# A change to a kernel

A Trainium2 kernel in Tile for eight cores. Each change is traced through the code before it is run; then its result is given, and at the end why.

## The inputs

From the reference program:

~~~python
kernel_name = 'mk_seq_postln_d1_jaxref_r4_e854fa'
~~~

The reference program's inputs, by name, type and shape, before any split over the cores:

~~~text
L0_attn_hidden_states: bfloat16 [2, 2048, 256]
L0_attn_Wq: bfloat16 [256, 256]
L0_attn_bq: bfloat16 [256]
L0_attn_Wk: bfloat16 [256, 256]
L0_attn_bk: bfloat16 [256]
L0_attn_Wv: bfloat16 [256, 256]
L0_attn_bv: bfloat16 [256]
L0_ffn_W_r: bfloat16 [256, 256]
L0_ffn_W_k: bfloat16 [256, 256]
L0_ffn_W_v: bfloat16 [256, 256]
L0_ffn_mu_r: bfloat16 [256]
L0_ffn_mu_k: bfloat16 [256]
~~~

## The kernel

This version passes the check below.

~~~python
import contextlib
import numpy as np
import ml_dtypes
import concourse.bass as bass
import concourse.tile as tile
from concourse import mybir
BF = mybir.dt.bfloat16
F32 = mybir.dt.float32
ACT = mybir.ActivationFunctionType
ALU = mybir.AluOpType
NEED = 608
LO, HI = 1e-30, 1e25
GROUPS = [list(range(8))]
S = 2048
D = 256
def input_shard_spec():
    return {"L0_attn_hidden_states": ("core_a", None, None)}
def _rope():
    inv = np.power(np.float32(10000.0), np.float32(-2.0) * np.arange(8, dtype=np.float32) / np.float32(16.0))
    ang = np.arange(S, dtype=np.float32)[:, None] * inv[None, :].astype(np.float32)
    cos, sin = np.repeat(np.cos(ang), 2, axis=1).T, np.repeat(np.sin(ang), 2, axis=1).T
    sgn = np.where(np.arange(16) % 2 == 0, -1.0, 1.0)[:, None]
    slot = np.concatenate([cos, sin * sgn], axis=0)
    return np.tile(slot, (4, 1)).astype(np.float32)
def _tables():
    tab = _rope()
    tabe = np.stack([tab[:, (512 * c - 1) % S] for c in range(4)])[:, :, None]
    mask = np.ones((4, 1, 1), np.float32)
    mask[0] = 0.0
    m = np.arange(128)
    ident = np.eye(128, dtype=np.float32)
    dup = ((m[:, None] // 32 == m[None, :] // 32) & (m[:, None] % 16 == m[None, :] % 16)).astype(np.float32)
    perm = np.zeros((128, 128), np.float32)
    for a in range(4):
        for e in range(16):
            perm[16 * a + e, 32 * a + e] = 1.0
            perm[16 * a + (e ^ 1), 32 * a + 16 + e] = 1.0
    return tab, tabe, mask, np.concatenate([ident, dup, perm], axis=1)
def kernel(tc, ins, outs):
    nc = tc.nc
    x = ins["L0_attn_hidden_states"]
    out = outs[0]
    bf = ml_dtypes.bfloat16
    tab_np, tabe_np, mask_np, const_np = _tables()
    tab_d = nc.inline_tensor(tab_np.astype(bf), name="ropetab")
    tabe_d = nc.inline_tensor(tabe_np.astype(bf), name="ropeext")
    mask_d = nc.inline_tensor(mask_np, name="maskx")
    const_d = nc.inline_tensor(const_np.astype(bf), name="constm")
    PE, AC, DV = mybir.EngineType.PE, mybir.EngineType.Activation, mybir.EngineType.DVE
    with contextlib.ExitStack() as st:
        cp = st.enter_context(tc.sbuf_pool(name="cp", bufs=1))
        pp = st.enter_context(tc.sbuf_pool(name="pp", bufs=16))
        wk = st.enter_context(tc.sbuf_pool(name="wk", bufs=2))
        ps_sc = st.enter_context(tc.psum_pool(name="ps_sc", bufs=2))
        ps_av = st.enter_context(tc.psum_pool(name="ps_av", bufs=1))
        ps_mi = st.enter_context(tc.psum_pool(name="ps_mi", bufs=1))
        pid = nc.sync.partition_id()
        xs = [cp.tile([128, 4, D], BF, name=f"xs{s}") for s in range(4)]
        tab = [cp.tile([128, 512], BF, name=f"tab{s}") for s in range(4)]
        wq = cp.tile([128, 2, D], BF, name="wq")
        wkk = cp.tile([128, 2, D], BF, name="wkk")
        wv = cp.tile([128, 2, D], BF, name="wv")
        const = cp.tile([128, 384], BF, name="const")
        brow = [cp.tile([64, 4], BF, name=f"brow{i}") for i in range(2)]
        tabe = cp.tile([128, 1], BF, name="tabe")
        maskx = cp.tile([1, 1], F32, name="maskx")
        xe = cp.tile([1, D], BF, name="xe")
        bvb = cp.tile([128, D], BF, name="bvb")
        mu = cp.tile([128, 2, 2], BF, name="mu")
        wf = {n: cp.tile([128, 2, D], BF, name=n) for n in ("W_r", "W_k", "W_v")}
        off0 = nc.sync.snap((pid % 4) * 512)
        nc.scalar.dma_start(out=const[:], in_=const_d[:, :])
        nc.scalar.dma_start(out=wq[:], in_=ins["L0_attn_Wq"].rearrange("(h p) d -> p h d", p=128))
        nc.scalar.dma_start(out=wkk[:], in_=ins["L0_attn_Wk"].rearrange("(h p) d -> p h d", p=128))
        nc.gpsimd.dma_start(out=brow[0][:], in_=ins["L0_attn_bq"].rearrange("(g p) -> p g", p=64))
        nc.gpsimd.dma_start(out=brow[1][:], in_=ins["L0_attn_bk"].rearrange("(g p) -> p g", p=64))
        nc.scalar.preload_act_table_set("natural_log_exp_and_others")
        nc.sync.dma_start(out=xs[0][:, 3, :], in_=x[0][bass.ds(off0 + 384, 128), :])
        nc.sync.dma_start(out=tab[0][:], in_=tab_d[:, bass.ds(off0, 512)])
        nc.sync.dma_start(
            out=xs[0][:, 0:3, :], in_=x[0][bass.ds(off0, 384), :].rearrange("(t p) d -> p t d", p=128)
        )
        offs = [off0] + [nc.sync.snap(((pid + s) % 4) * 512) for s in range(1, 4)]
        c4 = nc.sync.snap(pid % 4)
        def load_slab(s):
            nc.sync.dma_start(
                out=xs[s][:], in_=x[0][bass.ds(offs[s], 512), :].rearrange("(t p) d -> p t d", p=128)
            )
            nc.sync.dma_start(out=tab[s][:], in_=tab_d[:, bass.ds(offs[s], 512)])
        load_slab(1)
        nc.sync.dma_start(out=wv[:], in_=ins["L0_attn_Wv"].rearrange("(h p) d -> p h d", p=128))
        load_slab(2)
        load_slab(3)
        nc.sync.dma_start(out=xe[:], in_=x[0][bass.ds(offs[3] + 511, 1), :])
        nc.sync.dma_start(out=tabe[:], in_=tabe_d[bass.ds(c4, 1), :, :].rearrange("o p f -> (o p) f"))
        nc.sync.dma_start(out=maskx[:], in_=mask_d[bass.ds(c4, 1), :, :].rearrange("o p f -> (o p) f"))
        ident = const[:, 0:128]
        dup = const[:, 128:256]
        perm = const[0:64, 256:384]
        eps = cp.tile([128, 1], F32, name="eps")
        dummy = cp.tile([128, 512], BF, name="dummy")
        vaug = cp.tile([128, 16, 16, 32], BF, name="vaug")
        wst = {n: cp.tile([128, 2, 4, 128], BF, name="wst" + n) for n in "kq"}
        bcol = cp.tile([128, 8], F32, name="bcol")
        xT = [cp.tile([128, 2, 512], BF, name=f"xT{s}") for s in range(4)]
        xeT = cp.tile([128, 2, 1], BF, name="xeT")
        KT = [[cp.tile([128, 512], BF, name=f"KT{g}{s}") for s in range(4)] for g in range(4)]
        Q = {
            "P": cp.tile([128, 4, 256], BF, name="QTP"),
            "Q": cp.tile([128, 4, 129], BF, name="QTQ"),
            "R": cp.tile([128, 4, 128], BF, name="QTR"),
        }
        xbv = cp.tile([128, 4, D], F32, name="xbv")
        xbve = cp.tile([1, D], F32, name="xbve")
        mv1 = cp.tile([128, 5, 2], F32, name="mv1")
        rds = cp.tile([128, 5, 16], F32, name="rds")
        fl = cp.tile([128, 2], BF, name="fl")
        efl = cp.tile([128, 8, 2], BF, name="efl")
        ones = cp.tile([128, 128], BF, name="ones")
        fits = [cp.tile([128, 80], BF, name=f"fits{i}") for i in range(2)]
        worst = cp.tile([128, 1], mybir.dt.int32, name="worst")
        mvb = cp.tile([128, 2], F32, name="mvb")
        rsb = cp.tile([128, 1], F32, name="rsb")
        rs1 = cp.tile([128, 5], F32, name="rs1")
        mv2 = cp.tile([128, 4, 2], F32, name="mv2")
        rs2 = cp.tile([128, 4], F32, name="rs2")
        def stack(src, dst, eng):
            eng.tensor_copy(out=dst[..., 0:16], in_=src)
            nd = len(src.shape)
            pat = "p a (i two) -> p a i two" if nd == 3 else "p b a (i two) -> p b a i two"
            s2 = src.rearrange(pat, two=2)
            d2 = dst[..., 16:32].rearrange(pat, two=2)
            eng.tensor_copy(out=d2[..., 0], in_=s2[..., 1])
            eng.tensor_copy(out=d2[..., 1], in_=s2[..., 0])
        def stack_w(n, w, eng, g0, g1):
            for h in range(2) if g1 - g0 > 1 else (slice(0, 2),):
                s = w[:, h, 64 * g0 : 64 * g1]
                d = wst[n][:, h, g0:g1, :]
                if isinstance(h, slice):
                    stack(
                        s.rearrange("p h (a e) -> p h a e", e=16),
                        d.rearrange("p h g (a e) -> p h (g a) e", e=32),
                        eng,
                    )
                else:
                    stack(
                        s.rearrange("p (a e) -> p a e", e=16), d.rearrange("p g (a e) -> p (g a) e", e=32), eng
                    )
        nc.gpsimd.memset(vaug[:, 0:4, :, 16:32], 1.0)
        nc.gpsimd.memset(vaug[:, 4:16, :, 16:32], 1.0)
        nc.gpsimd.memset(mv1[:], 1.0)
        nc.gpsimd.memset(rds[:], 1.0)
        nc.gpsimd.memset(fl[:], 0.0)
        nc.gpsimd.memset(ones[:], 1.0)
        stack_w("q", wq, nc.gpsimd, 1, 4)
        stack_w("k", wkk, nc.gpsimd, 1, 4)
        nc.gpsimd.dma_start(out=bvb[:], in_=ins["L0_attn_bv"][None, :].to_broadcast([128, D]))
        for i, n in enumerate(("mu_r", "mu_k")):
            nc.gpsimd.dma_start(out=mu[:, i, :], in_=ins["L0_ffn_" + n].rearrange("(h p) -> p h", p=128))
        for n in ("W_r", "W_k", "W_v"):
            nc.gpsimd.dma_start(out=wf[n][:], in_=ins["L0_ffn_" + n].rearrange("(h p) d -> p h d", p=128))
        for t in range(4):
            nc.gpsimd.tensor_add(out=xbv[:, t, :], in0=xs[0][:, t, :], in1=bvb[:])
        nc.gpsimd.tensor_add(out=xbve[:], in0=xe[:], in1=bvb[0:1, :])
        W = {"P": 256, "Q": 129, "R": 128}
        spare = [None]
        area, debt = [0], [0]
        def mi(shape, dt, name):
            if spare[0]:
                spare[0] *= -1
                if spare[0] > 0:
                    return ps_av.tile(shape, dt, tag="av", name=name)
            return ps_mi.tile(shape, dt, tag="mi", name=name)
        def warm(ps, n, w=512, start=True):
            for _ in range(n):
                nc.tensor.matmul(ps[:, 0:w], lhsT=dummy[:, 0:128], rhs=dummy[:, 0:w], start=start, stop=True)
        def transpose_slab(s):
            ps = mi([128, 2, 512], BF, "tps")
            area[0] += 1024
            for h in range(2):
                for t in range(4):
                    nc.tensor.transpose(
                        ps[:, h, 128 * t : 128 * t + 128], xs[s][:, t, h * 128 : (h + 1) * 128], ident
                    )
            nc.vector.tensor_copy(out=xT[s][:], in_=ps[:])
        def proj_k(g, s, lo, hi):
            ps = mi([128, hi - lo], F32, "kps")
            area[0] += 2 * (hi - lo)
            for h in range(2):
                nc.tensor.matmul(
                    ps[:], lhsT=wst["k"][:, h, g, :], rhs=xT[s][:, h, lo:hi], start=h == 0, stop=h == 1
                )
            nc.vector.scalar_tensor_tensor(
                out=KT[g][s][:, lo:hi],
                in0=ps[:],
                scalar=bcol[:, 4 + g : 5 + g],
                in1=tab[s][:, lo:hi],
                op0=ALU.add,
                op1=ALU.mult,
            )
        qtmp = {}
        def q_parts(blk, g):
            if blk == "P":
                return [(lambda h: xT[0][:, h, 0:256], tab[0][:, 0:256])]
            if blk == "Q":
                return [(lambda h: xT[0][:, h, 256:384], tab[0][:, 256:384]), (lambda h: xeT[:, h, :], tabe[:])]
            return [(lambda h: xT[0][:, h, 384:512], tab[0][:, 384:512])]
        def q1(blk, gs):
            n = W[blk]
            ps = mi([128, len(gs), n], F32, "qps")
            area[0] += 2 * len(gs) * n
            t = wk.tile([128, len(gs), n], BF, tag=f"qt{blk}{len(gs)}", name="qtmp", bufs=1)
            qtmp[blk, gs] = t
            for i, g in enumerate(gs):
                lo = 0
                for rhs, tb in q_parts(blk, g):
                    m = tb.shape[1]
                    for h in range(2):
                        nc.tensor.matmul(
                            ps[:, i, lo : lo + m], lhsT=wst["q"][:, h, g, :], rhs=rhs(h), start=h == 0, stop=h == 1
                        )
                    lo += m
            for i, g in enumerate(gs):
                lo = 0
                for rhs, tb in q_parts(blk, g):
                    m = tb.shape[1]
                    nc.vector.scalar_tensor_tensor(
                        out=t[:, i, lo : lo + m],
                        in0=ps[:, i, lo : lo + m],
                        scalar=bcol[:, g : g + 1],
                        in1=tb,
                        op0=ALU.add,
                        op1=ALU.mult,
                    )
                    lo += m
        def q2(blk, gs, eng=None):
            n = len(gs) * W[blk]
            ps = mi([128, n], F32, "qps2")
            area[0] += n
            nc.tensor.matmul(
                ps[:], lhsT=dup, rhs=qtmp[blk, gs][:].rearrange("p g n -> p (g n)"), start=True, stop=True
            )
            o = Q[blk][:, gs[0] : gs[-1] + 1, :].rearrange("p g n -> p (g n)")
            if eng is nc.scalar:
                nc.scalar.copy(out=o, in_=ps[:])
            else:
                nc.vector.tensor_copy(out=o, in_=ps[:])
        vdone = set()
        def proj_v(t2):
            ps = mi([128, 2, 256], F32, "vps")
            area[0] += 1024
            for i in range(2):
                s, t = divmod(2 * t2 + i, 4)
                for h in range(2):
                    nc.tensor.matmul(
                        ps[:, i, :],
                        lhsT=xT[s][:, h, t * 128 : t * 128 + 128],
                        rhs=wv[:, h, :],
                        start=h == 0,
                        stop=h == 1,
                    )
            nc.vector.tensor_copy(
                out=vaug[:, 2 * t2 : 2 * t2 + 2, :, 0:16], in_=ps[:].rearrange("p i (a e) -> p i a e", e=16)
            )
            vdone.update((2 * t2, 2 * t2 + 1))
        wT = {}
        def ffn_weights(n, i):
            ps = mi([128, 2, 256], BF, "wps")
            area[0] += 512
            for ch in range(2):
                for dh in range(2):
                    nc.tensor.transpose(
                        ps[:, ch, dh * 128 : dh * 128 + 128], wf[n][:, dh, ch * 128 : ch * 128 + 128], ident
                    )
            t = cp.tile([128, 2, 256], BF, name=n + "T")
            nc.vector.tensor_copy(out=t[:], in_=ps[:])
            if i is None:
                wT[n] = t
                return
            cur = cp.tile([128, 2, 256], BF, name=n + "cur")
            prv = cp.tile([128, 2, 256], BF, name=n + "prv")
            muf = cp.tile([128, 2], F32, name=n + "mu")
            muc = cp.tile([128, 2], F32, name=n + "muc")
            nc.gpsimd.tensor_copy(out=muf[:], in_=mu[:, i, :])
            nc.gpsimd.tensor_scalar(out=muc[:], in0=mu[:, i, :], scalar1=-1.0, scalar2=1.0, op0=ALU.mult, op1=ALU.add)
            for ch in range(2):
                for o, m in ((cur, muf), (prv, muc)):
                    nc.gpsimd.tensor_scalar(
                        out=o[:, ch, :], in0=t[:, ch, :], scalar1=m[:, ch : ch + 1], scalar2=None, op0=ALU.mult
                    )
            wT[n] = (cur, prv)
        ctxT = {}
        hh = {}
        x1s = {3: cp.tile([128, D], BF, name="x1b")}
        x1T = [cp.tile([128, 2, 129], BF, name=f"x1T{j}") for j in range(4)]
        def ln_var(dst, var):
            nc.scalar.activation(out=dst, in_=var, func=ACT.Ln, bias=eps[: dst.shape[0], :])
        def ln_rs(dst):
            nc.scalar.activation(out=dst, in_=dst, func=ACT.Exp, scale=-0.5)
        def pa_t(blk, parts):
            ps = mi([128, len(parts), 512], BF, "cps")
            area[0] += 512 * len(parts)
            for i, (lo, r, idx) in enumerate(parts):
                for g in range(4):
                    nc.tensor.transpose(
                        ps[:r, i, 128 * g : 128 * g + 128], ctxT[blk, g][:, lo : lo + r], ident
                    )
            for i, (lo, r, idx) in enumerate(parts):
                v = ps[:r, i, :].rearrange("p (a e) -> p a e", e=32)
                rd = rds[:, idx, :]
                nc.vector.reciprocal(out=rd[:r, :], in_=v[:, :, 16])
                t = wk.tile([128, 16, 16], F32, tag=f"hh{idx}", name=f"hh{idx}", bufs=1)
                hh[idx] = t
                nc.vector.tensor_tensor(
                    out=t[:r], in0=v[:, :, 0:16], in1=rd[:r, :].unsqueeze(2).to_broadcast([r, 16, 16]), op=ALU.mult
                )
        def pa_add(idx, r, resid, eng):
            h2 = hh[idx][:r].rearrange("p a e -> p (a e)")
            eng.tensor_tensor(out=h2, in0=h2, in1=resid, op=ALU.add)
        def pa_bn(idx, r):
            h2 = hh[idx][:r].rearrange("p a e -> p (a e)")
            bn = wk.tile([128, 6], F32, tag="bn", name="bn")
            nc.vector.bn_stats(out=bn[:r, :], in_=h2)
            nc.vector.bn_aggr(out=mv1[:r, idx, :], in_=bn[:r, :])
        def norm1(idx, r, eng):
            x1 = wk.tile([128, D], BF, tag=f"x1{idx}", name=f"x1{idx}", bufs=1)
            x1s[idx] = x1
            eng.tensor_scalar(
                out=x1[:r, :],
                in0=hh[idx][:r].rearrange("p a e -> p (a e)"),
                scalar1=mv1[:r, idx, 0:1],
                scalar2=rs1[:r, idx : idx + 1],
                op0=ALU.subtract,
                op1=ALU.mult,
            )
        def norm_ext():
            norm1(4, 1, nc.vector)
            x1 = x1s[4]
            nc.vector.tensor_scalar(out=x1[0:1, :], in0=x1[0:1, :], scalar1=maskx[:], scalar2=None, op0=ALU.mult)
        def px(j, ext=False):
            ps = mi([128, 2, 130], BF, "xps")
            area[0] += 256
            for h in range(2):
                c = slice(h * 128, h * 128 + 128)
                nc.tensor.transpose(ps[:, h, 0:128], x1s[j][:, c], ident)
                if ext:
                    nc.tensor.transpose(ps[:, h, 128:129], x1s[4][0:1, c], ident[0:1, 0:1])
            nc.vector.tensor_copy(out=x1T[j][:, :, 1:129], in_=ps[:, :, 0:128])
            if j < 3:
                nc.vector.tensor_copy(out=x1T[j + 1][:, :, 0:1], in_=ps[:, :, 127:128])
            if ext:
                nc.vector.tensor_copy(out=x1T[0][:, :, 0:1], in_=ps[:, :, 128:129])
        def mixed(j, n):
            xt = x1T[j]
            return [(wT[n][0], h, xt[:, h, 1:129]) for h in range(2)] + [
                (wT[n][1], h, xt[:, h, 0:128]) for h in range(2)
            ]
        pe_busy = [False]
        def r_mm(ps, j):
            for i, (w, h, a) in enumerate(mixed(j, "W_r")):
                nc.tensor.matmul(ps, lhsT=a, rhs=w[:, h, :], start=i == 0, stop=i == 3)
        def k_mm(ps, j):
            for dh in range(2):
                for i, (w, h, a) in enumerate(mixed(j, "W_k")):
                    nc.tensor.matmul(
                        ps[:, 128 * dh : 128 * dh + 128],
                        lhsT=w[:, h, dh * 128 : dh * 128 + 128],
                        rhs=a,
                        start=i == 0,
                        stop=i == 3,
                    )
        def v_mm(ps, ka):
            for h in range(2):
                nc.tensor.matmul(
                    ps, lhsT=ka[:, 128 * h : 128 * h + 128], rhs=wT["W_v"][:, h, :], start=h == 0, stop=h == 1
                )
        def add_bn(y, x1, mv, eng):
            eng.tensor_tensor(out=y, in0=y, in1=x1[:], op=ALU.add)
            bn = wk.tile([128, 6], F32, tag="bn", name="bn")
            return lambda: (nc.vector.bn_stats(out=bn[:], in_=y), nc.vector.bn_aggr(out=mv, in_=bn[:]))
        eR = [cp.tile([128, D], F32, name=f"eR{j}") for j in range(4)]
        kR = [cp.tile([128, D], BF, name=f"kR{j}") for j in range(4)]
        kA = [cp.tile([128, D], BF, name=f"kA{j}") for j in range(4)]
        yT = [cp.tile([128, D], F32, name=f"yT{j}") for j in range(4)]
        bank, bns = {}, {}
        def r_part(j):
            bank["r", j] = mi([128, D], F32, "rps")
            area[0] += 1024
            r_mm(bank["r", j][:], j)
        def r_exp(j):
            nc.scalar.activation(out=eR[j][:], in_=bank["r", j][:], func=ACT.Exp, scale=-1.0)
        def r_add(j):
            nc.vector.tensor_scalar(
                out=eR[j][:], in0=eR[j][:], scalar1=1e30, scalar2=1.0, op0=ALU.min, op1=ALU.add
            )
        def r_rec(j, i):
            e = eR[j][:, 128 * i : 128 * i + 128]
            nc.vector.reciprocal(out=e, in_=e)
        def k_part(j, eng):
            ps = mi([128, D], F32, "kps2")
            area[0] += 1024
            k_mm(ps, j)
            nc.vector.tensor_scalar(out=kR[j][:], in0=ps[:], scalar1=0.0, scalar2=None, op0=ALU.max)
            eng.tensor_tensor(out=kA[j][:], in0=kR[j][:], in1=kR[j][:], op=ALU.mult)
        def v_part(j, eng):
            ps = mi([128, D], F32, "vps2")
            area[0] += 512
            v_mm(ps[:], kA[j])
            nc.vector.tensor_tensor(out=yT[j][:], in0=ps[:], in1=eR[j][:], op=ALU.mult)
            bns[j] = add_bn(yT[j][:], x1s[j], mv2[:, j, :], eng)
        def y_bn(j):
            bns[j]()
        def final_norm(dst, y, mv, rs, eng):
            eng.tensor_scalar(out=dst, in0=y, scalar1=mv, scalar2=rs, op0=ALU.subtract, op1=ALU.mult)
        ys = {n: cp.tile([128, len(n), D], BF, name="y" + n) for n in ("1", "02", "3")}
        es = {n: cp.tile([128, 8, len(n), D], BF, name="e" + n) for n in ys}
        def gather(src, dst):
            with tc.collective(replica_groups=GROUPS, shared_outs=[dst], sems=1) as cc:
                (recv,) = cc.sems
                inc = cc.remote_dma_broadcast_einops(dst, src, remote_sem=recv, repeat="R p f -> S p R f")
                cc.wait_inc(recv, inc, acquire=[dst])
        def finish(n, norm):
            if norm:
                for i, c in enumerate(n):
                    j = int(c)
                    final_norm(ys[n][:, i, :], yT[j][:], mv2[:, j, 0:1], rs2[:, j : j + 1], nc.vector)
            gather(ys[n][:].rearrange("p t d -> p (t d)"), es[n][:].rearrange("p r t d -> p r (t d)"))
            for i, c in enumerate(n):
                nc.sync.dma_start(out=ov[:, :, int(c), :], in_=es[n][:, :, i, :])
        ov = out.rearrange("b (c t p) d -> p (b c) t d", c=4, t=4, p=128)
        def pack(units, lead=0):
            out, n = [], 512
            for u in units:
                if n + W[u[0]] > 512:
                    out.append([])
                    n = 0
                out[-1].append(u)
                n += W[u[0]]
            return out
        OWN = (3, 0, 1, 2)
        groups = [[[("R", 0, k, h) for k in ks] for h in range(3)] for ks in (OWN[:1], OWN[1:])]
        banks = [[("R", 0, k, 3) for k in range(4)]]
        lists = [
            pack(
                [(blk, g, k, h) for blk in "PQR" for g in range(4) for k in range(16) if (blk, g) != ("R", 0) or k > 3]
            )
            for h in range(4)
        ]
        banks += [one for row in zip(*lists) for one in row]
        groups += [banks[i : i + 3] for i in range(0, len(banks), 3)]
        end = {u[0]: i for i, gr in enumerate(groups) for bk in gr for u in bk}
        scs, pts, avs = {}, {}, {}
        def cols(units, u):
            lo = sum(W[q[0]] for q in units[:u])
            return slice(lo, lo + W[units[u][0]])
        def scores(i):
            sc = ps_sc.tile([128, 3, 512], F32, tag="sc", name="sc")
            scs[i] = sc
            for u in range(4):
                for b, units in enumerate(groups[i]):
                    if u >= len(units):
                        continue
                    blk, g, k, h = units[u]
                    p = slice(32 * h, 32 * h + 32)
                    s, t = divmod(k, 4)
                    nc.tensor.matmul(
                        sc[:, b, cols(units, u)],
                        lhsT=KT[g][s][p, t * 128 : t * 128 + 128],
                        rhs=Q[blk][p, g, :],
                        start=True,
                        stop=True,
                    )
        def expo(i):
            if i < 3:
                pt = cp.tile([128, 3, 512], BF, name=f"ptx{i}")
            else:
                pt = pp.tile([128, 3, 512], BF, tag="pt", name="pt")
            pts[i] = pt
            ws = [cols(bk, len(bk) - 1).stop for bk in groups[i]]
            b = 0
            while b < len(ws):
                e = b
                while e < len(ws) and ws[e] == ws[b]:
                    e += 1
                nc.scalar.activation(
                    out=pt[:, b:e, 0 : ws[b]], in_=scs[i][:, b:e, 0 : ws[b]], func=ACT.Exp, scale=0.25
                )
                b = e
        pend = []
        def av_add(i):
            for b, units in enumerate(groups[i]):
                for u in range(len(units)):
                    pend.append((units[u], i, b, u))
            pend.sort(key=lambda q: q[0])
        def idle(n):
            if pend and pend[0][0][:2] in avs and pend[0][0][2] > 0:
                o = avs[pend[0][0][:2]]
                w = min(128, o.shape[1])
                n = max(n, 0)
                for _ in range(n):
                    nc.tensor.matmul(
                        o[:, 0:w], lhsT=dummy[:, 0:128], rhs=dummy[:, 0:w], start=False, stop=False
                    )
                return n
            return 0
        def av_burst(left):
            if not pend:
                return
            cur = pend[0][0][:2]
            if cur[0] != "P" and (chr(ord(cur[0]) - 1), 3) not in ctxT:
                return
            while pend and left and pend[0][0][:2] == cur and pend[0][0][2] in vdone:
                if [q[0][2:] for q in pend[:4]] != [(pend[0][0][2], h) for h in range(4)]:
                    break
                left -= 1
                n = W[cur[0]]
                if cur not in avs:
                    avs[cur] = ps_av.tile([128, n], F32, tag="av", name="av")
                for (blk, g, k, h), gi, b, u in [pend.pop(0) for _ in range(4)]:
                    nc.tensor.matmul(
                        avs[cur][32 * h : 32 * h + 32, :],
                        lhsT=vaug[:, k, 4 * g + h, :],
                        rhs=pts[gi][:, b, cols(groups[gi][b], u)],
                        start=k == 0,
                        stop=k == 15,
                    )
                if k == 15:
                    t = cp.tile([128, n], BF, name=f"ctxT{blk}{g}")
                    nc.vector.tensor_copy(out=t[:], in_=avs[cur][:])
                    ctxT[cur] = t
        hb = cp.tile([128, 16, 16], F32, name="hb")
        bnb = cp.tile([128, 2, 6], F32, name="bnb")
        def pb(g0, g1, i):
            m = g1 - g0
            ps = mi([128, m, 128], BF, "cpsB")
            for g in range(g0, g1):
                nc.tensor.transpose(ps[:, g - g0, :], ctxT["R", g][:], ident)
            v = ps[:].rearrange("p g (a e) -> p (g a) e", e=32)
            rd = rds[:, 3, 4 * g0 : 4 * g1]
            nc.vector.reciprocal(out=rd, in_=v[:, :, 16])
            o = hb[:, 4 * g0 : 4 * g1, :]
            nc.vector.tensor_tensor(
                out=o, in0=v[:, :, 0:16], in1=rd.unsqueeze(2).to_broadcast([128, 4 * m, 16]), op=ALU.mult
            )
            o2 = o.rearrange("p a e -> p (a e)")
            nc.vector.tensor_tensor(out=o2, in0=o2, in1=xbv[:, 3, 64 * g0 : 64 * g1], op=ALU.add)
            nc.vector.bn_stats(out=bnb[:, i, :], in_=o2)
        feed, pre = {}, {}
        def at(slot, *fns):
            feed.setdefault(slot, []).extend(fns)
        def act(slot, *fns):
            pre.setdefault(slot, []).extend(fns)
        def V(t2):
            return lambda: proj_v(t2)
        def T(s):
            return lambda: transpose_slab(s)
        def K(g, s):
            return lambda: proj_k(g, s, 0, 512)
        def xe_T():
            ps = mi([128, 2, 2], BF, "xeps")
            for h in range(2):
                nc.tensor.transpose(ps[:, h, 0:1], xe[:, h * 128 : (h + 1) * 128], ident[0:1, 0:1])
            nc.vector.tensor_copy(out=xeT[:], in_=ps[:, :, 0:1])
        def end_early():
            spare[0] = None
        def q(f, blk, *gs):
            return lambda: f(blk, gs)
        plan = {
            1: [T(1)],
            2: [K(0, 1)],
            3: [T(2)],
            4: [K(0, 2), V(0)],
            5: [T(3), V(1)],
            6: [K(0, 3), V(2)],
            7: [q(q1, "P", 1), V(3)],
            8: [q(q2, "P", 1), V(4)],
            9: [K(1, 0), V(5)],
            10: [V(6), V(7)],
            11: [end_early, K(1, 1)],
            13: [K(1, 2)],
            15: [K(1, 3)],
            17: [q(q1, "P", 2)],
            18: [q(q2, "P", 2)],
            19: [K(2, 0)],
            21: [K(2, 1)],
            23: [K(2, 2)],
            25: [K(2, 3)],
            27: [q(q1, "P", 3)],
            28: [q(q2, "P", 3)],
            30: [K(3, 0)],
            32: [K(3, 1)],
            34: [K(3, 2)],
            36: [K(3, 3)],
            37: [xe_T],
            38: [q(q1, "Q", 0, 1)],
            39: [q(q2, "Q", 0, 1)],
            40: [q(q1, "Q", 2, 3)],
            41: [q(q2, "Q", 2, 3)],
            42: [q(q1, "R", 1, 2, 3)],
            43: [q(q2, "R", 1, 2, 3)],
            20: [lambda: ffn_weights("W_r", 0)],
            22: [lambda: ffn_weights("W_k", 1)],
            24: [lambda: ffn_weights("W_v", None)],
        }
        for s, fs in plan.items():
            at(s, *fs)
        AV0 = 11
        VE, PO = nc.vector, nc.gpsimd
        Z = end["P"] + 3
        at(Z, lambda: pa_t("P", [(0, 128, 0), (128, 128, 1)]))
        for j in range(2):
            at(Z, lambda j=j: pa_add(j, 128, xbv[:, j, :], PO))
            at(Z + 2 + j, lambda j=j: pa_bn(j, 128))
        act(Z + 5, lambda: ln_var(rs1[:, 0:2], mv1[:, 0:2, 1]))
        act(Z + 6, lambda: ln_rs(rs1[:, 0:2]))
        at(Z + 6, lambda: norm1(0, 128, VE), lambda: norm1(1, 128, VE))
        at(Z + 8, lambda: px(0))
        at(Z + 9, lambda: px(1))
        def ffn(j, s):
            at(s, lambda: r_part(j))
            act(s + 1, lambda: r_exp(j))
            at(s + 1, lambda: r_add(j), lambda: r_rec(j, 0))
            at(s + 2, lambda: k_part(j, PO), lambda: r_rec(j, 1))
            at(s + 4, lambda: v_part(j, PO))
            at(s + 6, lambda: y_bn(j))
        ffn(1, Z + 11)
        act(Z + 19, lambda: ln_var(rs2[:, 1:2], mv2[:, 1:2, 1]))
        act(Z + 20, lambda: ln_rs(rs2[:, 1:2]))
        at(Z + 20, lambda: finish("1", True))
        Z = end["Q"] + 2
        at(Z, lambda: pa_t("Q", [(128, 1, 4), (0, 128, 2)]))
        at(Z, lambda: pa_add(4, 1, xbve[:], PO), lambda: pa_add(2, 128, xbv[:, 2, :], PO))
        at(Z + 1, lambda: pa_bn(4, 1), lambda: pa_bn(2, 128))
        act(Z + 3, lambda: ln_var(rs1[:, 2:5], mv1[:, 2:5, 1]))
        act(Z + 4, lambda: ln_rs(rs1[:, 2:5]))
        at(Z + 4, norm_ext, lambda: norm1(2, 128, VE))
        at(Z + 5, lambda: px(2, True))
        ffn(0, Z + 6)
        ffn(2, Z + 9)
        act(Z + 16, lambda: ln_var(rs2[:, 0:3], mv2[:, 0:3, 1]))
        act(Z + 17, lambda: ln_rs(rs2[:, 0:3]))
        at(Z + 14, lambda: pb(0, 3, 0))
        at(Z + 17, lambda: finish("02", True))
        def count_fits():
            rv = rds[:].rearrange("p a b -> p (a b)")
            nc.gpsimd.tensor_scalar(out=fits[0][:], in0=rv, scalar1=LO, scalar2=None, op0=ALU.is_ge)
            nc.gpsimd.tensor_scalar(out=fits[1][:], in0=rv, scalar1=HI, scalar2=None, op0=ALU.is_le)
            nc.gpsimd.tensor_tensor(out=fits[0][:], in0=fits[0][:], in1=fits[1][:], op=ALU.mult)
        def send_fits():
            ps = mi([128, 80], F32, "fps")
            nc.tensor.matmul(ps[:], lhsT=ones[:], rhs=fits[0][:], start=True, stop=True)
            nc.vector.tensor_reduce(out=fl[:, 0:1], in_=ps[:], axis=mybir.AxisListType.X, op=ALU.min)
            gather(fl[:], efl[:])
        def last_rows(check=False):
            pb(3, 4, 1)
            nc.vector.bn_aggr(out=mvb[:], in_=bnb[:].rearrange("p a b -> p (a b)"))
            ln_var(rsb[:], mvb[:, 1:2])
            ln_rs(rsb[:])
            h2 = hb[:].rearrange("p a e -> p (a e)")
            final_norm(x1s[3][:], h2, mvb[:, 0:1], rsb[:], VE)
            if check:
                count_fits()
            px(3)
            if check:
                send_fits()
            p0 = ps_sc.tile([128, 3, 512], F32, tag="sc", name="pr")
            p1 = ps_sc.tile([128, 3, 512], F32, tag="sc", name="pk")
            e = eR[3]
            r_mm(p0[:, 0, 0:256], 3)
            nc.scalar.activation(out=e[:], in_=p0[:, 0, 0:256], func=ACT.Exp, scale=-1.0)
            VE.tensor_scalar(out=e[:], in0=e[:], scalar1=1e18, scalar2=None, op0=ALU.min)
            nc.scalar.activation(out=e[:], in_=e[:], func=ACT.Ln, bias=1.0)
            nc.scalar.activation(out=e[:], in_=e[:], func=ACT.Exp, scale=-1.0)
            k_mm(p1[:, 0, 0:256], 3)
            VE.tensor_scalar(out=kR[3][:], in0=p1[:, 0, 0:256], scalar1=0.0, scalar2=None, op0=ALU.max)
            VE.tensor_tensor(out=kA[3][:], in0=kR[3][:], in1=kR[3][:], op=ALU.mult)
            v_part(3, VE)
            y_bn(3)
            ln_var(rs2[:, 3:4], mv2[:, 3, 1:2])
            ln_rs(rs2[:, 3:4])
            final_norm(ys["3"][:, 0, :], yT[3][:], mv2[:, 3, 0:1], rs2[:, 3:4], VE)
        def with_maximum():
            m32 = cp.tile([128, 32], BF, name="m32")
            mrow = cp.tile([128, 256], BF, name="mrow")
            erow = cp.tile([128, 128], BF, name="erow")
            for t in (m32, mrow, erow):
                nc.vector.memset(t[:], 0.0)
            for h in range(4):
                nc.vector.memset(erow[32 * h : 32 * h + 1, :], 1.0)
            for blk in "PQR":
                n = W[blk]
                for g in range(4):
                    sums = ps_av.tile([128, n], F32, tag="av", name="av")
                    for h in range(4):
                        p = slice(32 * h, 32 * h + 32)
                        for lo in range(0, n, 128):
                            r = min(128, n - lo)
                            mx = wk.tile([128, 4], F32, tag="mx", name="mx")
                            m1 = wk.tile([128, 1], F32, tag="m1", name="m1")
                            for s in range(4):
                                ps = mi([128, 512], F32, "mps")
                                nc.tensor.matmul(
                                    ps[:r, :], lhsT=Q[blk][p, g, lo : lo + r], rhs=KT[g][s][p, :], start=True, stop=True
                                )
                                nc.vector.reduce_max(out=mx[:r, s : s + 1], in_=ps[:r, :], axis=mybir.AxisListType.X)
                            nc.vector.reduce_max(out=m1[:r, :], in_=mx[:r, :], axis=mybir.AxisListType.X)
                            nc.vector.tensor_scalar(
                                out=m32[:r, 0:1], in0=m1[:r, :], scalar1=-1.0, scalar2=None, op0=ALU.mult
                            )
                            ps = mi([32, 128], BF, "mtp")
                            nc.tensor.transpose(ps[:, 0:r], m32[:r, :], ident[:r, :r])
                            nc.vector.tensor_copy(out=mrow[p, lo : lo + r], in_=ps[:, 0:r])
                        for k in range(16):
                            s, t = divmod(k, 4)
                            sc = ps_sc.tile([128, 3, 512], F32, tag="sc", name="sc")
                            pt = pp.tile([128, 3, 512], BF, tag="pt", name="pt")
                            nc.tensor.matmul(
                                sc[:, 0, 0:n],
                                lhsT=KT[g][s][p, t * 128 : t * 128 + 128],
                                rhs=Q[blk][p, g, :],
                                start=True,
                                stop=False,
                            )
                            nc.tensor.matmul(sc[:, 0, 0:n], lhsT=erow[p, :], rhs=mrow[p, 0:n], start=False, stop=True)
                            nc.scalar.activation(out=pt[:, 0, 0:n], in_=sc[:, 0, 0:n], func=ACT.Exp, scale=0.25)
                            nc.tensor.matmul(
                                sums[p, :], lhsT=vaug[:, k, 4 * g + h, :], rhs=pt[:, 0, 0:n], start=k == 0, stop=k == 15
                            )
                    nc.vector.tensor_copy(out=ctxT[blk, g][:], in_=sums[:])
            pa_t("P", [(0, 128, 0), (128, 128, 1)])
            pa_t("Q", [(128, 1, 4), (0, 128, 2)])
            for idx, r, resid in [(j, 128, xbv[:, j, :]) for j in range(3)] + [(4, 1, xbve[:])]:
                pa_add(idx, r, resid, VE)
                pa_bn(idx, r)
            ln_var(rs1[:], mv1[:, :, 1])
            ln_rs(rs1[:])
            norm_ext()
            for j in range(3):
                norm1(j, 128, VE)
                px(j, j == 2)
            for j in range(3):
                r_part(j)
                r_exp(j)
                r_add(j)
                r_rec(j, 0)
                r_rec(j, 1)
                k_part(j, VE)
                v_part(j, VE)
                y_bn(j)
            ln_var(rs2[:, 0:3], mv2[:, 0:3, 1])
            ln_rs(rs2[:, 0:3])
            pb(0, 3, 0)
            last_rows()
            for n in ys:
                finish(n, n != "3")
        with tc.manual_schedule(engines={PE, AC, DV}):
            nc.vector.memset(dummy[:], 0.0)
            nc.vector.memset(eps[:], 1e-5)
            stack_w("q", wq, nc.vector, 0, 1)
            stack_w("k", wkk, nc.vector, 0, 1)
            p0 = ps_sc.tile([128, 3, 512], F32, tag="sc", name="p0")
            p1 = ps_sc.tile([128, 3, 1024], BF, tag="sc", name="p1")
            warm(p1[:, 0, :].bitcast(F32), 7)
            tv = p0[:, 0, 0:128].bitcast(BF).rearrange("p (h n) -> p h n", h=2)
            for h in range(2):
                nc.tensor.transpose(tv[:, h, :], xs[0][:, 3, h * 128 : (h + 1) * 128], ident)
            nc.vector.tensor_copy(out=xT[0][:, :, 384:512], in_=tv)
            warm(p1[:, 0, :].bitcast(F32), 1)
            bps = ps_av.tile([128, 512], F32, tag="av", name="bps")
            for i, n in ((0, "q"), (1, "k")):
                for h in range(2):
                    nc.tensor.matmul(
                        p0[:, 1 + i, 0:128], lhsT=wst[n][:, h, 0, :], rhs=xT[0][:, h, 384:512], start=h == 0, stop=h == 1
                    )
                nc.tensor.matmul(bps[:, 4 * i : 4 * i + 4], lhsT=perm, rhs=brow[i][:], start=True, stop=True)
                nc.vector.tensor_copy(out=bcol[:, 4 * i : 4 * i + 4], in_=bps[:, 4 * i : 4 * i + 4])
            qb0 = cp.tile([128, 128], BF, name="qb0")
            for o, b, c in ((qb0[:], 1, 0), (KT[0][0][:, 384:512], 2, 4)):
                nc.vector.scalar_tensor_tensor(
                    out=o,
                    in0=p0[:, b, 0:128],
                    scalar=bcol[:, c : c + 1],
                    in1=tab[0][:, 384:512],
                    op0=ALU.add,
                    op1=ALU.mult,
                )
            for h in range(2):
                for t in range(3):
                    nc.tensor.transpose(
                        p1[:, h, 128 * t : 128 * t + 128], xs[0][:, t, h * 128 : (h + 1) * 128], ident
                    )
            qp = ps_mi.tile([128, 128], F32, tag="mi", name="qp")
            nc.tensor.matmul(qp[:], lhsT=dup, rhs=qb0[:], start=True, stop=True)
            nc.scalar.copy(out=Q["R"][:, 0, :], in_=qp[:])
            for h in range(2):
                nc.vector.tensor_copy(out=xT[0][:, h, 0:384], in_=p1[:, h, 0:384])
            warm(bps, 1)
            scores(0)
            warm(bps, 2)
            expo(0)
            spare[0] = -1
            q1("P", (0,))
            proj_k(0, 0, 0, 384)
            q2("P", (0,), nc.scalar)
            scores(1)
            av_add(0)
            for i in range(1, len(groups)):
                for f in pre.get(i, ()):
                    f()
                expo(i)
                if i + 1 < len(groups):
                    scores(i + 1)
                if i > AV0:
                    av_burst(4)
                av_add(i)
                area[0] = 0
                for f in feed.get(i, ()):
                    f()
                if i > AV0:
                    debt[0] = max(debt[0] + NEED - area[0], -512)
                    debt[0] -= 128 * idle(min(8, -(-debt[0] // 128)))
            assert max(feed) < len(groups) and max(pre) < len(groups)
            while pend:
                av_burst(99)
            last_rows(True)
            nc.vector.tensor_reduce(
                out=worst[0:1, :], in_=efl[0:1, :, 0], axis=mybir.AxisListType.X, op=ALU.min
            )
        finish("3", False)
        low = nc.values_load(worst[0:1, 0:1], min_val=0, max_val=128)
        with tc.If(low < 128, preferred_fallthrough_block=False):
            with_maximum()
~~~

## The check

Each version is built for the chip and then run in the instruction-level simulator with its race detector on. The run must end, and the outputs must be finite and agree with the reference within bounds. A version can fail by a data race, a semaphore race, a deadlock, NaN or inf, wrong values, a read of memory that it has not written, or a refusal by the build. The simulator fills memory that was never written with NaN and refuses most reads of bytes that still belong to an earlier tile. Tile gives a tile its slot at its first write; tiles of one tag take their slots in the order in which the code first writes them, while other ready work may be reordered; a deadlock over slots is found when the kernel is built.

## Change 1, to the kernel above

~~~diff
--- before.py
+++ after.py
@@ -121,6 +121,8 @@
         worst = cp.tile([128, 1], mybir.dt.int32, name="worst")
         mvb = cp.tile([128, 2], F32, name="mvb")
         rsb = cp.tile([128, 1], F32, name="rsb")
+        half = cp.tile([128, 1], F32, name="half")
+        nc.gpsimd.memset(half[:], -0.5)
         rs1 = cp.tile([128, 5], F32, name="rs1")
         mv2 = cp.tile([128, 4, 2], F32, name="mv2")
         rs2 = cp.tile([128, 4], F32, name="rs2")
@@ -295,6 +297,8 @@
         x1T = [cp.tile([128, 2, 129], BF, name=f"x1T{j}") for j in range(4)]
         def ln_var(dst, var):
             nc.scalar.activation(out=dst, in_=var, func=ACT.Ln, bias=eps[: dst.shape[0], :])
+        def rs_pow(dst, var):
+            nc.gpsimd.scalar_tensor_tensor(out=dst, in0=var, scalar=1e-5, in1=half[:], op0=ALU.add, op1=ALU.pow)
         def ln_rs(dst):
             nc.scalar.activation(out=dst, in_=dst, func=ACT.Exp, scale=-0.5)
         def pa_t(blk, parts):
@@ -654,8 +658,7 @@
         def last_rows(check=False):
             pb(3, 4, 1)
             nc.vector.bn_aggr(out=mvb[:], in_=bnb[:].rearrange("p a b -> p (a b)"))
-            ln_var(rsb[:], mvb[:, 1:2])
-            ln_rs(rsb[:])
+            rs_pow(rsb[:], mvb[:, 1:2])
             h2 = hb[:].rearrange("p a e -> p (a e)")
             final_norm(x1s[3][:], h2, mvb[:, 0:1], rsb[:], VE)
             if check:
@@ -676,8 +679,7 @@
             VE.tensor_tensor(out=kA[3][:], in0=kR[3][:], in1=kR[3][:], op=ALU.mult)
             v_part(3, VE)
             y_bn(3)
-            ln_var(rs2[:, 3:4], mv2[:, 3, 1:2])
-            ln_rs(rs2[:, 3:4])
+            rs_pow(rs2[:, 3:4], mv2[:, 3, 1:2])
             final_norm(ys["3"][:, 0, :], yT[3][:], mv2[:, 3, 0:1], rs2[:, 3:4], VE)
         def with_maximum():
             m32 = cp.tile([128, 32], BF, name="m32")
~~~

### Trace

1. The hunks, in order.
   - Hunk 1 adds `half`, a [128, 1] F32 tile in `cp` (bufs=1), and `nc.gpsimd.memset(half[:], -0.5)`.
   - Hunk 2 adds `rs_pow`, one GpSimd `scalar_tensor_tensor` with add, then pow.
   - Hunk 3 replaces the Ln/Exp pair on `rsb` with `rs_pow(rsb[:], mvb[:, 1:2])`.
   - Hunk 4 replaces the pair on `rs2[:, 3:4]` with `rs_pow(rs2[:, 3:4], mv2[:, 3, 1:2])`.
   - No PSUM bank or explicit semaphore changes. `half` is the one new tag.

2. Hunk 1: is `half` written before its first read, in full? The memset covers 128 partitions by 1 element, and the tile has its own name and slot. Both reads occur in `last_rows`, traced long after. Reader and writer are both on GpSimd, where the Trainium skill's GPSIMD page warns that program order alone does not join the eight cores. Here each core reads only the partitions it wrote, and Tile also tracks the dependency. Growth is 4 bytes per partition before padding, so the space sum is skipped.

3. Hunk 2, arithmetic: is the value the same? Previously `ln_var` gave ln(var + 1e-5), since `eps` is memset to 1e-5, and `ln_rs` gave exp(-0.5·that). Now (var + 1e-5) pow -0.5 is the same quantity. The order is in0 op0 scalar, then op1 in1, as in `proj_k` where add with `bcol` precedes mult with `tab`. Thus the base is var + 1e-5 and the exponent is -0.5, not reversed. With var = 0 the result is about 316; with var = 1 it is about 1. Variance from `bn_aggr` is nonnegative, so the base stays positive and no NaN arises.

4. Hunk 3, shapes and memory: `rsb[:]`, `mvb[:, 1:2]` and `half[:]` are each [128, 1] F32 in SBUF, starting at partition 0. No operand is PSUM, which GpSimd cannot access. Column 1 of `mvb` is the variance, as the old `ln_var` took it. `bn_aggr` on VectorE writes `mvb` first; `final_norm` on VectorE reads `rsb` afterwards. Both edges cross engines, and Tile generates their waits from the tile accesses.

5. Hunk 4: `mv2[:, 3, 1:2]` is [128, 1]: index 3 drops its axis and 1:2 keeps one column. `y_bn(3)` writes `mv2[:, 3, :]` before it. Does the write to `rs2[:, 3:4]` meet the earlier `rs2[:, 0:3]` users? The columns are disjoint, and `finish("02", True)` reads columns 0 and 2 only. No conflict follows.

6. Does moving this work onto GpSimd close a wait cycle? `manual_schedule` names PE, Activation and DVE, so GpSimd order remains Tile's. The first `rs_pow` needs `bn_aggr`, which needs only `pb(3, 4, 1)`. `count_fits` on GpSimd follows and needs `rds`, already written by that `pb`. The second needs `y_bn(3)`, behind `px(3)`, `send_fits` and the FFN on PE and DVE. If the fits gather occupied GpSimd first, its source `fl` needs the matmul on `ones` and `fits[0]`, both earlier than `rs2`. Every core sends the same gathers in the same order, and none of those sends before `finish("3", False)` needs `rs2[:, 3:4]`. No cycle appears.

7. What waits left with the ACT pairs? They ordered only `mvb`→`rsb` and `mv2`→`rs2`, and the new instruction carries both. The remaining ACT Ln and Exp on `e` use the preloaded set, so no table concern arises. In `with_maximum`, `last_rows()` runs again inside the If; its GpSimd instruction rewrites `rsb` after its earlier reader, a tracked dependence. `half` persists there.

8. Is the instruction itself legal on GpSimd? The passing code uses `tensor_scalar` and `tensor_tensor` there, and `scalar_tensor_tensor` only on VectorE. The Trainium skill does not say whether GpSimd accepts this form or pow with a tensor exponent. The printed operands meet the memory, dtype and partition rules; support for the opcode stays the open risk and gives the only route to a refusal.

9. Weighing: ordering, initialisation, shapes and value all close. The riskiest new access is VectorE's read of `rs2[:, 3:4]` after GpSimd's write, closed by `final_norm(ys["3"][:, 0, :], yT[3][:], mv2[:, 3, 0:1], rs2[:, 3:4], VE)` depending on that tile. The forecast is a pass, with a build refusal of pow in this form as the main alternative.

Verdict before the run: it passes the check (chance of passing: 57 in 100).

### Result

The version was refused by the build.

~~~text
ValueError: I-2830: Engine Pool is invalid for TensorScalarPtr instruction. Must be DVE. A scalar_tensor_tensor runs only on the Vector engine (DVE), and the compiler refuses the program. Use nc.vector.scalar_tensor_tensor
~~~

## Trying a fix

Step 8 left this open. The message refuses `scalar_tensor_tensor` on Pool, which is `rs_pow`, both calls included. A repair must use a form already printed on `nc.gpsimd`: `tensor_scalar` with add, then pow. The exponent -0.5 becomes an immediate, so `half` loses its only reader.

~~~diff
--- before.py
+++ after.py
@@ -122,6 +122,4 @@
         mvb = cp.tile([128, 2], F32, name="mvb")
         rsb = cp.tile([128, 1], F32, name="rsb")
-        half = cp.tile([128, 1], F32, name="half")
-        nc.gpsimd.memset(half[:], -0.5)
         rs1 = cp.tile([128, 5], F32, name="rs1")
         mv2 = cp.tile([128, 4, 2], F32, name="mv2")
@@ -299,5 +297,5 @@
             nc.scalar.activation(out=dst, in_=var, func=ACT.Ln, bias=eps[: dst.shape[0], :])
         def rs_pow(dst, var):
-            nc.gpsimd.scalar_tensor_tensor(out=dst, in0=var, scalar=1e-5, in1=half[:], op0=ALU.add, op1=ALU.pow)
+            nc.gpsimd.tensor_scalar(out=dst, in0=var, scalar1=1e-5, scalar2=-0.5, op0=ALU.add, op1=ALU.pow)
         def ln_rs(dst):
             nc.scalar.activation(out=dst, in_=dst, func=ACT.Exp, scale=-0.5)
~~~

`tensor_scalar` with two operators and two immediates already runs on GpSimd for `muc`, so the opcode refusal should go. The value stays (var + 1e-5) to the power -0.5, from SBUF operands of [128, 1]. Both edges to VectorE remain tile dependencies. The remaining risk is that pow itself is refused on Pool, a fault the first refusal could hide; nothing printed runs pow. A pass is likelier than not. Chance of passing: 85 in 100.

The patched version was refused by the build.

~~~text
AssertionError: tensor_scalar on nc.gpsimd: op0=add and op1=pow must each be one of bypass, add, subtract, mult, max, min, is_equal, is_gt, is_ge, is_le, is_lt, the Pool engine's TENSOR_SCALAR op set (neuron-cc: NCC_IXCG966 "Instruction engine check failed (Pool)"; a bit-vector op pair is a Vector-engine-only form there, NCC_IBIR766). not_equal and the bit-vector ops run on nc.vector.tensor_scalar; divide, pow, mod and abs_max on neither engine's tensor_scalar
~~~

### A second try, on top of the first

The first try cured the opcode refusal, but its replacement form was wrong: another refusal, of the operator, now shows. The message limits `tensor_scalar` on Pool to bypass, add, subtract, mult, max, min and five compares, and says that pow runs on neither engine's `tensor_scalar`. In `rs_pow`, `op0=ALU.add` is on that list and `op1=ALU.pow` is not. Moving the line to `nc.vector` would therefore not help. To keep the change, a repair must keep the reciprocal root off the Ln and Exp pair, yet leave pow out of every `tensor_scalar`. The add can stay there alone. The pow then needs two tensor inputs, so `half`, removed by the first try, returns with its memset as the exponent of a `tensor_tensor`, an opcode the kernel already issues on GpSimd. Editing `rs_pow` mends both calls.

~~~diff
--- before.py
+++ after.py
@@ -122,4 +122,6 @@
         mvb = cp.tile([128, 2], F32, name="mvb")
         rsb = cp.tile([128, 1], F32, name="rsb")
+        half = cp.tile([128, 1], F32, name="half")
+        nc.gpsimd.memset(half[:], -0.5)
         rs1 = cp.tile([128, 5], F32, name="rs1")
         mv2 = cp.tile([128, 4, 2], F32, name="mv2")
@@ -297,5 +299,6 @@
             nc.scalar.activation(out=dst, in_=var, func=ACT.Ln, bias=eps[: dst.shape[0], :])
         def rs_pow(dst, var):
-            nc.gpsimd.tensor_scalar(out=dst, in0=var, scalar1=1e-5, scalar2=-0.5, op0=ALU.add, op1=ALU.pow)
+            nc.gpsimd.tensor_scalar(out=dst, in0=var, scalar1=1e-5, scalar2=None, op0=ALU.add)
+            nc.gpsimd.tensor_tensor(out=dst, in0=dst, in1=half[:], op=ALU.pow)
         def ln_rs(dst):
             nc.scalar.activation(out=dst, in_=dst, func=ACT.Exp, scale=-0.5)
~~~

The lone add is in the printed Pool set, and `tensor_tensor` takes var + 1e-5 as base and -0.5 as exponent. The pow works in place on one column, each core on its own partitions, and Tile orders the pair and the read on VectorE. `half` adds one small tile. The open risk is whether Pool's `tensor_tensor` accepts pow; the message's limit names only `tensor_scalar`. That makes a pass likelier than not, without certainty. Chance of passing: 70 in 100.

The patched version passed the check.

The run confirms that Pool accepts the lone add in `tensor_scalar` and pow in `tensor_tensor`; the patched version was not run on a chip. The patch cures the fault for the check and keeps the change, giving up only the single fused instruction. The first try's "A repair must use a form already printed on `nc.gpsimd`" is too strong: before the change both statistics went through `ln_var` and `ln_rs` on ScalarE, and that version passes.

## Why change 1 failed

The deciding rule stands in the build's first message: a `scalar_tensor_tensor` runs only on the Vector engine. Shapes, dtypes and values do not enter into it. Before the change both statistics went through `ln_var` and `ln_rs` on ScalarE, so no such instruction was on Pool.

The first try showed a second rule, on the operator: pow is in neither the Pool engine's nor the Vector engine's `tensor_scalar`, whatever its other operator, while Pool's `tensor_tensor` accepted it.

On a chip. The build refuses this version, so no program exists and nothing reaches a chip.

The trace in hindsight. Step 8 reached the right place: "support for the opcode stays the open risk and gives the only route to a refusal". Step 9 then forecast a pass with that question still open, kept a build refusal only as the main alternative, and named VectorE's read of `rs2[:, 3:4]` as the "riskiest new access" instead.

The printed code pointed the other way. Every `scalar_tensor_tensor` in the passing kernel is `nc.vector`, in `proj_k`, `q1` and the opening block, while GpSimd gets `tensor_scalar`, `tensor_tensor`, `tensor_add`, `tensor_copy`, `memset` and DMAs. That is a hint; the rule itself stands only in the message.

Step 8 also named pow with a tensor exponent as a doubt. The runs separate the two doubts: the fused form was refused on Pool, and pow with the tensor exponent `half` passed there as a `tensor_tensor`. An operator has to be checked against each instruction form, as the refusal of the first try shows.

Step 6 says that none of the sends before `finish("3", False)` needs `rs2[:, 3:4]`, which holds. Step 7's "`half` persists there" holds as well. Step 6 is wrong in two details that did not decide the result. `bn_aggr` reads all of `bnb`, so it needs `pb(0, 3, 0)` as well as `pb(3, 4, 1)`. The `rds` that `count_fits` reads is written by its `memset`, by `pa_t` and by both calls of `pb`, not by the last `pb` alone. All these writes come earlier in the code and none needs `rsb` or `rs2[:, 3:4]`, so they close no cycle.

To carry over. When a change moves arithmetic to another engine, check that this engine may run that instruction form with that operator, apart from operands and memory; a `scalar_tensor_tensor` is accepted on the Vector engine only, and pow is in the `tensor_scalar` of neither the Pool engine nor the Vector engine.
